# A change to a kernel

A Trainium2 kernel in Tile for eight cores. Each change is traced through the code before it is run; then its result is given, and at the end why.

## The inputs

From the reference program:

~~~python
kernel_name = 'mk_adj_resnorm_d2_adj_r2_e39ee8'
~~~

The reference program's inputs, by name, type and shape, before any split over the cores:

~~~text
x: bfloat16 [4096, 128]
adj: bfloat16 [4096, 4096]
L0_gnn_d_list: bfloat16 [3, 4096]
L0_gnn_weight: bfloat16 [128, 128]
L0_gnn_filt: bfloat16 [3, 4096]
L0_gnn_bias: bfloat16 [128]
L1_gnn_W_in: bfloat16 [128, 128]
L1_gnn_W_out: bfloat16 [128, 128]
~~~

## The kernel

This version passes the check below.

~~~python
import concourse.bass as bass
from concourse import mybir
from concourse.replica_groups import get_cc_xor_peer_info
from concourse.masks import make_identity
F32 = mybir.dt.float32
BF = mybir.dt.bfloat16
ACTF = mybir.ActivationFunctionType
ALU = mybir.AluOpType
AX = mybir.AxisListType
ET = mybir.EngineType
GROUPS = [list(range(8))]
EPS = 1e-5
def input_shard_spec():
    return {}
def kernel(tc, ins, outs):
    nc = tc.nc
    x, adj = ins["x"], ins["adj"]
    w0, wi, wo = ins["L0_gnn_weight"], ins["L1_gnn_W_in"], ins["L1_gnn_W_out"]
    dl, fl, bias = ins["L0_gnn_d_list"], ins["L0_gnn_filt"], ins["L0_gnn_bias"]
    out = outs[0]
    adj_own = adj.rearrange("(q c b a e) j -> c q b a e j", q=4, c=8, b=2, a=32, e=2)
    x_own = x.rearrange("(q c b a e) f -> c q a b (e f)", q=4, c=8, b=2, a=32, e=2)
    x_all = x.rearrange("(q w a e) f -> q a w (e f)", q=4, w=16, a=32, e=2)
    dl_own = dl.rearrange("r (q c s) -> c (r q) s", q=4, c=8)
    fl_own = fl.rearrange("r (q c s) -> c (r q) s", q=4, c=8)
    out_v = out.rearrange("(q c b a e) f -> b q a c (e f)", q=4, c=8, b=2, a=32, e=2)
    with (
        tc.sbuf_pool(name="sb", bufs=1) as sb,
        tc.sbuf_pool(name="tmp", bufs=3) as tmp,
        tc.psum_pool(name="ps", bufs=1) as ps,
    ):
        def bank(n, shape=(128, 512), dt=F32):
            return ps.tile(list(shape), dt, name=f"bank{n}", tag=f"bank{n}")
        L = [[sb.tile([128, 4, 512], BF, name=f"L{k}_{g}") for g in range(2)] for k in range(4)]
        fill = sb.tile([128, 512], BF, name="fill")
        AT = sb.tile([128, 16, 16, 32], F32, name="AT")
        AN = sb.tile([128, 4, 4096], BF, name="AN")
        X = sb.tile([128, 16, 258], BF, name="X")
        XO = sb.tile([128, 4, 128], BF, name="XO")
        Tm = [sb.tile([128, 128], BF, name=f"Tm{k}") for k in range(4)]
        Tall = [sb.tile([128, 8, 128], BF, name=f"Tall{k}") for k in range(4)]
        X1b = [sb.tile([128, 130], BF, name=f"X1b{k}") for k in range(4)]
        X1T = [sb.tile([128, 2, 128], BF, name=f"X1T{h}") for h in range(2)]
        Ym = [sb.tile([128, 2, 128], BF, name=f"Ym{h}") for h in range(2)]
        Yall = [sb.tile([128, 8, 2, 128], BF, name=f"Yall{h}") for h in range(2)]
        Qp = [sb.tile([128, 8, 130], BF, name=f"Qp{q}") for q in range(4)]
        Qall = [sb.tile([128, 8, 130], BF, name=f"Qall{q}") for q in range(4)]
        QT = sb.tile([128, 4, 4, 32], BF, name="QT")
        W0 = sb.tile([128, 128], BF, name="W0")
        WI = sb.tile([128, 128], BF, name="WI")
        WO = sb.tile([128, 128], BF, name="WO")
        BI = sb.tile([1, 128], BF, name="BI")
        ones1 = sb.tile([1, 128], BF, name="ones1")
        ones12 = sb.tile([12, 1], F32, name="ones12")
        ident = sb.tile([128, 128], BF, name="ident")
        D = sb.tile([12, 128], BF, name="D")
        FL = sb.tile([12, 128], BF, name="FL")
        V = sb.tile([12, 128], F32, name="V")
        V2 = sb.tile([12, 2, 2, 4, 32], F32, name="V2")
        M4 = sb.tile([12, 4], F32, name="M4")
        S = sb.tile([128, 4], F32, name="S")
        G = [sb.tile([128, 256], BF, name=f"G{h}") for h in range(2)]
        Z = [sb.tile([128, 128], F32, name=f"Z{k}") for k in range(4)]
        eps = sb.tile([128, 1], F32, name="eps")
        dmy = sb.tile([128, 1], F32, name="dmy")
        rdeg = sb.tile([128, 4], F32, name="rdeg")
        Fm = [sb.tile([128, 2, 128], BF, name=f"Fm{b}") for b in range(2)]
        Fall = [sb.tile([128, 8, 2, 128], BF, name=f"Fall{b}") for b in range(2)]
        Y = [sb.tile([128, 128], F32, name=f"Y{k}") for k in range(4)]
        ATb = AT[:].rearrange("p w k c -> p w (k c)").bitcast(BF).rearrange("p w (i e) -> p w e i", e=2)
        def recip_deg(dst, deg, n):
            z = tmp.tile([128, n], F32, name="z")
            g = tmp.tile([128, n], F32, name="g")
            nc.vector.tensor_scalar(out=z[:], in0=deg, scalar1=0.0, scalar2=None, op0=ALU.is_le)
            nc.vector.scalar_tensor_tensor(out=g[:], in0=deg, scalar=0.0, in1=z[:], op0=ALU.max, op1=ALU.add)
            nc.vector.reciprocal(out=dst, in_=g[:])
        def ln_stats(srcs):
            st = tmp.tile([128, 2, 6], F32, name="st")
            mv = tmp.tile([128, 2, 2], F32, name="mv")
            sd = tmp.tile([128, 2], F32, name="sd")
            for m in range(2):
                nc.vector.bn_stats(out=st[:, m, :], in_=srcs[m])
            for m in range(2):
                nc.vector.bn_aggr(out=mv[:, m, :], in_=st[:, m, :])
            nc.scalar.activation(out=sd[:], in_=mv[:, :, 1], func=ACTF.Sqrt, bias=eps[:])
            return mv, sd
        def ln_apply(srcs, dsts, mv, sd):
            rs = tmp.tile([128, 2], F32, name="rs")
            nm = tmp.tile([128, 1], F32, name="nm")
            nc.vector.reciprocal(out=rs[:], in_=sd[:])
            nc.vector.scalar_tensor_tensor(
                out=nm[:], in0=mv[:, 1, 0:1], scalar=-1.0, in1=rs[:, 1:2], op0=ALU.mult, op1=ALU.mult
            )
            nc.vector.tensor_scalar(
                out=dsts[0], in0=srcs[0], scalar1=mv[:, 0, 0:1], scalar2=rs[:, 0:1], op0=ALU.subtract, op1=ALU.mult
            )
            nc.scalar.activation(out=dsts[1], in_=srcs[1], func=ACTF.Identity, scale=rs[:, 1:2], bias=nm[:])
        for b in range(2):
            nc.gpsimd.memset(Fall[b][:], 0.0)
        with (
            tc.manual_schedule(engines={ET.PE, ET.DVE, ET.Activation, ET.SP, ET.Pool}),
            tc.collective(
                replica_groups=GROUPS,
                shared_outs=[t[:] for t in (*Tall, *Yall, *Qall, *Fall)],
                sems=14,
            ) as cc,
        ):
            sems = cc.sems
            n_sent = [0]
            def send(dst, src, **pattern):
                sem = sems[n_sent[0]]
                n_sent[0] += 1
                inc = cc.remote_dma_broadcast_einops(dst[:], src, remote_sem=sem, **pattern)
                cc.wait_inc(sem, inc, acquire=[dst[:]])
            nc.vector.memset(X[:, :, 0:1], 1.0)
            nc.vector.memset(X[:, :, 257:258], 1.0)
            nc.gpsimd.memset(fill[:], 0.0)
            def keep_warm(n, b):
                junk = bank(b)
                for _ in range(n):
                    nc.tensor.matmul(junk[:], lhsT=fill[:, 0:128], rhs=fill[:], start=True, stop=True)
            def to_rank0(arm, r):
                chip = arm.logical - arm.logical % 8
                return get_cc_xor_peer_info(chip + r, r, node_id_4=arm.node_id_4)
            def gather(dst, src):
                sem = sems[n_sent[0]]
                n_sent[0] += 1
                for arm in tc.SwitchCoreId([ET.Pool]):
                    me = arm.logical % 8
                    peer = to_rank0(arm, me)
                    cc.remote_dma(
                        dst[:, me],
                        src[:],
                        remote_sem=sem,
                        pid=peer.peer_pid,
                        routing_id=peer.peer_routing_id,
                        dma_engine_mask=peer.peer_dma_mask,
                    )
                    if me == 0:
                        inc = sum(to_rank0(arm, r).peer_dma_mask.bit_count() for r in range(8))
                        cc.wait_inc(sem, inc, acquire=[dst[:]])
            for q in range(3):
                nc.scalar.dma_start(out=X[32 * q : 32 * q + 32, :, 1:257], in_=x_all[q])
            pid_s = nc.sync.partition_id()
            nc.sync.dma_start(out=D[:], in_=dl_own[bass.ds(pid_s, 1)].rearrange("o r s -> (o r) s"))
            nc.sync.dma_start(out=FL[:], in_=fl_own[bass.ds(pid_s, 1)].rearrange("o r s -> (o r) s"))
            for k in range(4):
                for g in range(2):
                    for q in range(4):
                        j0 = 1024 * q + 512 * g
                        nc.sync.dma_start(
                            out=L[k][g][32 * q : 32 * q + 32, :, :],
                            in_=adj_own[bass.ds(pid_s, 1), :, k // 2, :, k % 2, j0 : j0 + 512].rearrange(
                                "o q a j -> a (o q) j"
                            ),
                        )
                if k == 0:
                    nc.sync.dma_start(out=X[96:128, :, 1:257], in_=x_all[3])
            def load_rows(h, b, q):
                nc.sync.dma_start(
                    out=AN[32 * q : 32 * q + 32, 2 * b : 2 * b + 2, 2048 * h : 2048 * h + 2048],
                    in_=adj_own[bass.ds(pid_s, 1), q, b, :, :, 2048 * h : 2048 * h + 2048].rearrange(
                        "o a e j -> (o a) e j"
                    ),
                )
            for q in range(3):
                load_rows(0, 0, q)
            make_identity(nc, ident[:])
            pid_g = nc.gpsimd.partition_id()
            for q in range(4):
                nc.gpsimd.dma_start(
                    out=XO[32 * q : 32 * q + 32, :, :].rearrange("p (b e) f -> p b (e f)", b=2),
                    in_=x_own[bass.ds(pid_g, 1), q].rearrange("o a b f -> (o a) b f"),
                )
            nc.gpsimd.dma_start(out=W0[:], in_=w0[:, :])
            nc.gpsimd.dma_start(out=BI[:], in_=bias[:].unsqueeze(0))
            nc.gpsimd.dma_start(out=WI[:], in_=wi[:, :])
            nc.gpsimd.dma_start(out=WO[:], in_=wo[:, :])
            nc.vector.memset(eps[:], EPS)
            nc.scalar.activation(out=dmy[:], in_=eps[:], func=ACTF.Sqrt, bias=eps[:])
            nc.vector.memset(ones1[:], 1.0)
            nc.vector.memset(ones12[:], 1.0)
            for k in range(4):
                nc.vector.memset(X1b[k][:, 128:130], 1.0)
            for q in range(4):
                nc.vector.memset(Qp[q][:, :, 129:130], 0.0)
            nc.vector.tensor_reduce(
                out=M4[:], in_=ident[0:12, 0:12].rearrange("p (r q) -> p q r", r=3), axis=AX.X, op=ALU.add
            )
            nc.vector.tensor_tensor(out=V[:], in0=D[:], in1=D[:], op=ALU.mult)
            nc.vector.tensor_tensor(out=V[:], in0=V[:], in1=FL[:], op=ALU.mult)
            for q in range(4):
                nc.vector.tensor_scalar(
                    out=V2[:, :, :, q, :],
                    in0=V[:].rearrange("p (b a e) -> p b e a", b=2, e=2),
                    scalar1=M4[:, q : q + 1],
                    scalar2=None,
                    op0=ALU.mult,
                )
            keep_warm(8, 4)
            sps = bank(2, (128, 4))
            for k in range(4):
                nc.tensor.matmul(
                    sps[:, k : k + 1],
                    lhsT=V2[:, k // 2, k % 2].rearrange("p q a -> p (q a)"),
                    rhs=ones12[:],
                    start=True,
                    stop=True,
                )
            nc.scalar.copy(out=S[:], in_=sps[:])
            keep_warm(6, 4)
            def row_degree(k, acc):
                dg = tmp.tile([128, 1], F32, name="dg")
                nc.vector.tensor_reduce(
                    out=dg[:],
                    in_=acc[:, 0:258].rearrange("p (t s) -> p s t", s=129)[:, 0, :],
                    axis=AX.X,
                    op=ALU.add,
                )
                recip_deg(rdeg[:, k : k + 1], dg[:], 1)
            ups = [None, None]
            n_mm = [0, 0]
            def pass2(k, lo, hi, cores=range(8)):
                h = lo // 256
                if ups[h] is None:
                    ups[h] = bank(2 + 2 * h, (128, 256))
                for c in cores:
                    nc.tensor.matmul(
                        ups[h][:, lo - 256 * h : hi - 256 * h],
                        lhsT=Tall[k][:, c, :],
                        rhs=ATb[:, 2 * c + k // 2, k % 2, lo:hi],
                        start=(n_mm[h] == 0),
                        stop=(k == 3 and c == 7),
                        skip_group_check=True,
                    )
                    n_mm[h] += 1
            def pass1(k, acc, w0, w1):
                for w in range(w0, w1):
                    for e in range(2):
                        nc.tensor.matmul(
                            acc[:, e : e + 129],
                            lhsT=ATb[:, w, e, 128 * k : 128 * k + 128],
                            rhs=X[:, w, 129 * e : 129 * e + 129],
                            skip_group_check=True,
                            start=(w == 0 and e == 0),
                            stop=(w == 15 and e == 1),
                        )
            acc = None
            zps = [bank(n, (128, 128)) for n in (3, 5, 6, 7)]
            for k in range(4):
                for wq in range(4):
                    nc.vector.transpose(
                        out=AT[:, 4 * wq : 4 * wq + 4, 4 * k : 4 * k + 4, :].rearrange("p w k c -> p k w c"),
                        in_=L[k][wq // 2][:, :, 256 * (wq % 2) : 256 * (wq % 2) + 256]
                        .bitcast(F32)
                        .rearrange("p q (w a) -> p q w a", a=32),
                    )
                if k:
                    row_degree(k - 1, acc)
                acc = bank(k % 2)
                pass1(k, acc, 0, 8)
                if k == 2:
                    pass2(0, 0, 256)
                elif k == 3:
                    pass2(1, 256, 384)
                pass1(k, acc, 8, 16)
                if k == 0:
                    for m in range(4):
                        nc.tensor.matmul(zps[m][:], lhsT=ident[:], rhs=XO[:, m, :], start=True, stop=False)
                        nc.tensor.matmul(zps[m][:], lhsT=ones1[:], rhs=BI[:], start=False, stop=False)
                    keep_warm(3, 4)
                elif k == 1:
                    keep_warm(2, 4)
                elif k == 2:
                    pass2(0, 256, 384)
                    pass2(1, 0, 256)
                nc.scalar.activation(out=Tm[k][:], in_=acc[:, 1:129], func=ACTF.Copy, scale=S[:, k : k + 1])
                send(Tall[k], Tm[k][:], repeat="R p f -> S p R f")
            nc.scalar.copy(out=AN[96:128, 0, 0:1], in_=Tm[3][96:128, 0:1])
            load_rows(0, 0, 3)
            for q in range(4):
                load_rows(0, 1, q)
            for b in range(2):
                for q in range(4):
                    load_rows(1, b, q)
            row_degree(3, acc)
            pass2(0, 384, 512)
            pass2(1, 384, 512)
            pass2(2, 0, 256)
            pass2(2, 256, 512)
            pass2(3, 0, 256)
            def add_update(h):
                nc.scalar.copy(out=G[h][:], in_=ups[h][:])
                for m in range(2):
                    nc.tensor.matmul(
                        zps[2 * h + m][:], lhsT=G[h][:, 128 * m : 128 * m + 128], rhs=W0[:], start=False, stop=True
                    )
            zs = [[zps[2 * h + m][:] for m in range(2)] for h in range(2)]
            x1s = [[X1b[2 * h + m][:, 0:128] for m in range(2)] for h in range(2)]
            pass2(3, 256, 512, range(5))
            add_update(0)
            pass2(3, 256, 512, range(5, 8))
            st = ln_stats(zs[0])
            add_update(1)
            ln_apply(zs[0], x1s[0], *st)
            def p3out(units, ks):
                for k in ks:
                    for q, c0, t in units:
                        for c in range(c0, min(c0 + 3, 8)):
                            nc.tensor.matmul(
                                t[:, c - c0, :],
                                lhsT=AN[:, k, 1024 * q + 128 * c : 1024 * q + 128 * c + 128],
                                rhs=X1b[k][:, 0:129],
                                start=(k == 0 and c == c0),
                                stop=(k == 3),
                                skip_group_check=True,
                            )
            def p3out_units(q):
                return [
                    (q, c0, bank(n, (128, 3, 129)))
                    for c0, n in zip((0, 3, 6), ((0, 1, 2), (5, 4, 6), (0, 1, 2), (3, 7, 5))[q])
                ]
            def p3out_send(units):
                for q, c0, t in units:
                    n = min(3, 8 - c0)
                    if c0 == 3:
                        nc.vector.tensor_copy(out=Qp[q][:, c0 : c0 + n, 0:129], in_=t[:, 0:n, :])
                    else:
                        nc.scalar.copy(out=Qp[q][:, c0 : c0 + n, 0:129], in_=t[:, 0:n, :])
                send(Qall[q], Qp[q][:], rearrange="R p S f -> S p R f")
            def y_transpose(h):
                tp = bank(3 + 4 * h, (128, 2, 128), BF)
                for m in range(2):
                    nc.tensor.transpose(tp[:, m, :], X1b[2 * h + m][:, 0:128], ident[:])
                if h:
                    nc.vector.tensor_copy(out=X1T[h][:], in_=tp[:])
                else:
                    nc.scalar.copy(out=X1T[h][:], in_=tp[:])
            def y_send(h):
                yp = bank(3 + 4 * h, (128, 2, 128))
                for m in range(2):
                    nc.tensor.matmul(yp[:, m, :], lhsT=X1T[h][:, m, :], rhs=WI[:], start=True, stop=True)
                if h:
                    nc.vector.tensor_copy(out=Ym[h][:], in_=yp[:])
                else:
                    nc.scalar.copy(out=Ym[h][:], in_=yp[:])
                send(Yall[h], Ym[h][:], repeat="R p k f -> S p R k f")
            y_transpose(0)
            ln_apply(zs[1], x1s[1], *ln_stats(zs[1]))
            u0 = p3out_units(0)
            p3out(u0, (0, 1))
            y_send(0)
            u1 = p3out_units(1)
            p3out(u1[:1], (0, 1))
            y_transpose(1)
            p3out(u0, (2, 3))
            p3out_send(u0)
            y_send(1)
            p3out(u1[:1], (2, 3))
            p3out(u1[1:], range(4))
            p3out_send(u1)
            u2 = p3out_units(2)
            p3out(u2, range(4))
            p3out_send(u2)
            qs = sb.tile([128, 4, 129], F32, name="qs")
            qn = sb.tile([128, 4, 128], BF, name="qn")
            def qsum(q):
                nc.vector.tensor_reduce(
                    out=qs[:, q, :], in_=Qall[q][:, :, 0:129].rearrange("p r f -> p f r"), axis=AX.X, op=ALU.add
                )
            def qscale(q0):
                rc = tmp.tile([128, 2], F32, name="rc")
                recip_deg(rc[:], qs[:, q0 : q0 + 2, 128], 2)
                for q in (q0, q0 + 1):
                    nc.vector.tensor_scalar(
                        out=qn[:, q, :], in0=qs[:, q, 0:128], scalar1=rc[:, q - q0 : q - q0 + 1], scalar2=None, op0=ALU.mult
                    )
            qsum(0)
            u3 = p3out_units(3)
            p3out(u3, range(4))
            p3out_send(u3)
            accs = {}
            def p3in(k, lo=0, hi=4):
                if lo == 0:
                    accs[k] = bank((4, 6, 0, 1)[k], (128, 128))
                acc = accs[k]
                n = 8 * lo
                for k2 in range(lo, hi):
                    for c in range(8):
                        nc.tensor.matmul(
                            acc[:],
                            lhsT=ATb[:, 2 * c + k2 // 2, k2 % 2, 128 * k : 128 * k + 128],
                            rhs=Yall[k2 // 2][:, c, k2 % 2, :],
                            start=(n == 0),
                            stop=(n == 31),
                        )
                        n += 1
                if hi < 4:
                    return
                nc.scalar.activation(out=Z[k][:], in_=acc[:], func=ACTF.Copy, scale=rdeg[:, k : k + 1])
            def qtrans(q):
                tq = bank((2, 3, 7, 2)[q], (128, 128), BF)
                nc.tensor.transpose(tq[:], qn[:, q, :], ident[:])
                nc.scalar.copy(
                    out=QT[:, :, q, :].rearrange("f (b e) a -> f b e a", b=2),
                    in_=tq[:].rearrange("f (b a e) -> f b e a", b=2, e=2),
                )
            def tail_sum(h):
                op = bank((5, 3)[h], (128, 2, 128))
                for m in range(2):
                    nc.tensor.matmul(
                        op[:, m, :],
                        lhsT=ident[:],
                        rhs=X1b[2 * h + m][:, 0:128],
                        start=(m == 0),
                        stop=False,
                        skip_group_check=True,
                    )
                for m in range(2):
                    nc.tensor.matmul(
                        op[:, m, :],
                        lhsT=QT[:, 2 * h + m].rearrange("f q a -> f (q a)"),
                        rhs=WO[:],
                        start=False,
                        stop=True,
                        skip_group_check=True,
                    )
                for m in range(2):
                    k = 2 * h + m
                    nc.vector.tensor_tensor(out=Y[k][:], in0=Z[k][:], in1=op[:, m, :], op=ALU.add)
                return [Y[2 * h + m][:] for m in range(2)]
            def tail_out(h, ys, stats):
                ln_apply(ys, [Fm[h][:, m, :] for m in range(2)], *stats)
                gather(Fall[h], Fm[h])
            qsum(1)
            qscale(0)
            qsum(2)
            qsum(3)
            qscale(2)
            p3in(0)
            p3in(1)
            p3in(2)
            qtrans(0)
            p3in(3, 0, 2)
            for q in range(1, 4):
                qtrans(q)
            ys0 = tail_sum(0)
            st0 = ln_stats(ys0)
            p3in(3, 2, 4)
            tail_out(0, ys0, st0)
            ys1 = tail_sum(1)
            tail_out(1, ys1, ln_stats(ys1))
            for h in range(2):
                for q in range(4):
                    (nc.scalar if h and q % 2 else nc.sync).dma_start(
                        out=out_v[h, q], in_=Fall[h][32 * q : 32 * q + 32, :, :, :].rearrange("p c e f -> p c (e f)")
                    )
~~~

## The check

Each version is built for the chip and then run in the instruction-level simulator with its race detector on. The run must end, and the outputs must be finite and agree with the reference within bounds. A version can fail by a data race, a semaphore race, a deadlock, NaN or inf, wrong values, a read of memory that it has not written, or a refusal by the build. The simulator fills memory that was never written with NaN and refuses most reads of bytes that still belong to an earlier tile. Tile gives a tile its slot at its first write; tiles of one tag take their slots in the order in which the code first writes them, while other ready work may be reordered; a deadlock over slots is found when the kernel is built.

## Change 1, to the kernel above

~~~diff
--- before.py
+++ after.py
@@ -1,3 +1,4 @@
+from contextlib import ExitStack
 import concourse.bass as bass
 from concourse import mybir
 from concourse.replica_groups import get_cc_xor_peer_info
@@ -60,7 +61,6 @@
         M4 = sb.tile([12, 4], F32, name="M4")
         S = sb.tile([128, 4], F32, name="S")
         G = [sb.tile([128, 256], BF, name=f"G{h}") for h in range(2)]
-        Z = [sb.tile([128, 128], F32, name=f"Z{k}") for k in range(4)]
         eps = sb.tile([128, 1], F32, name="eps")
         dmy = sb.tile([128, 1], F32, name="dmy")
         rdeg = sb.tile([128, 4], F32, name="rdeg")
@@ -95,16 +95,25 @@
                 out=dsts[0], in0=srcs[0], scalar1=mv[:, 0, 0:1], scalar2=rs[:, 0:1], op0=ALU.subtract, op1=ALU.mult
             )
             nc.scalar.activation(out=dsts[1], in_=srcs[1], func=ACTF.Identity, scale=rs[:, 1:2], bias=nm[:])
-        for b in range(2):
-            nc.gpsimd.memset(Fall[b][:], 0.0)
-        with (
-            tc.manual_schedule(engines={ET.PE, ET.DVE, ET.Activation, ET.SP, ET.Pool}),
-            tc.collective(
-                replica_groups=GROUPS,
-                shared_outs=[t[:] for t in (*Tall, *Yall, *Qall, *Fall)],
-                sems=14,
-            ) as cc,
-        ):
+        with ExitStack() as stack:
+            stack.enter_context(
+                tc.manual_schedule(engines={ET.PE, ET.DVE, ET.Activation, ET.SP, ET.Pool})
+            )
+            nc.vector.memset(X[:, :, 0:1], 1.0)
+            nc.vector.memset(X[:, :, 257:258], 1.0)
+            nc.vector.memset(eps[:], EPS)
+            for q in range(3):
+                nc.scalar.dma_start(out=X[32 * q : 32 * q + 32, :, 1:257], in_=x_all[q])
+            nc.gpsimd.memset(fill[:], 0.0)
+            for b in range(2):
+                nc.vector.memset(Fall[b][:], 0.0)
+            cc = stack.enter_context(
+                tc.collective(
+                    replica_groups=GROUPS,
+                    shared_outs=[t[:] for t in (*Tall, *Yall, *Qall, *Fall)],
+                    sems=14,
+                )
+            )
             sems = cc.sems
             n_sent = [0]
             def send(dst, src, **pattern):
@@ -112,9 +121,6 @@
                 n_sent[0] += 1
                 inc = cc.remote_dma_broadcast_einops(dst[:], src, remote_sem=sem, **pattern)
                 cc.wait_inc(sem, inc, acquire=[dst[:]])
-            nc.vector.memset(X[:, :, 0:1], 1.0)
-            nc.vector.memset(X[:, :, 257:258], 1.0)
-            nc.gpsimd.memset(fill[:], 0.0)
             def keep_warm(n, b):
                 junk = bank(b)
                 for _ in range(n):
@@ -139,23 +145,27 @@
                     if me == 0:
                         inc = sum(to_rank0(arm, r).peer_dma_mask.bit_count() for r in range(8))
                         cc.wait_inc(sem, inc, acquire=[dst[:]])
-            for q in range(3):
-                nc.scalar.dma_start(out=X[32 * q : 32 * q + 32, :, 1:257], in_=x_all[q])
             pid_s = nc.sync.partition_id()
             nc.sync.dma_start(out=D[:], in_=dl_own[bass.ds(pid_s, 1)].rearrange("o r s -> (o r) s"))
             nc.sync.dma_start(out=FL[:], in_=fl_own[bass.ds(pid_s, 1)].rearrange("o r s -> (o r) s"))
-            for k in range(4):
+            pid_a = nc.scalar.partition_id()
+            def load_cols(k, g):
+                eng, pid = (nc.scalar, pid_a) if g and k < 3 else (nc.sync, pid_s)
+                for q in range(4):
+                    j0 = 1024 * q + 512 * g
+                    eng.dma_start(
+                        out=L[k][g][32 * q : 32 * q + 32, :, :],
+                        in_=adj_own[bass.ds(pid, 1), :, k // 2, :, k % 2, j0 : j0 + 512].rearrange(
+                            "o q a j -> a (o q) j"
+                        ),
+                    )
+            load_cols(0, 0)
+            load_cols(0, 1)
+            nc.sync.dma_start(out=X[96:128, :, 1:257], in_=x_all[3])
+            nc.scalar.activation(out=dmy[:], in_=eps[:], func=ACTF.Sqrt, bias=eps[:])
+            for k in (1, 2, 3):
                 for g in range(2):
-                    for q in range(4):
-                        j0 = 1024 * q + 512 * g
-                        nc.sync.dma_start(
-                            out=L[k][g][32 * q : 32 * q + 32, :, :],
-                            in_=adj_own[bass.ds(pid_s, 1), :, k // 2, :, k % 2, j0 : j0 + 512].rearrange(
-                                "o q a j -> a (o q) j"
-                            ),
-                        )
-                if k == 0:
-                    nc.sync.dma_start(out=X[96:128, :, 1:257], in_=x_all[3])
+                    load_cols(k, g)
             def load_rows(h, b, q):
                 nc.sync.dma_start(
                     out=AN[32 * q : 32 * q + 32, 2 * b : 2 * b + 2, 2048 * h : 2048 * h + 2048],
@@ -163,7 +173,7 @@
                         "o a e j -> (o a) e j"
                     ),
                 )
-            for q in range(3):
+            for q in range(4):
                 load_rows(0, 0, q)
             make_identity(nc, ident[:])
             pid_g = nc.gpsimd.partition_id()
@@ -176,8 +186,6 @@
             nc.gpsimd.dma_start(out=BI[:], in_=bias[:].unsqueeze(0))
             nc.gpsimd.dma_start(out=WI[:], in_=wi[:, :])
             nc.gpsimd.dma_start(out=WO[:], in_=wo[:, :])
-            nc.vector.memset(eps[:], EPS)
-            nc.scalar.activation(out=dmy[:], in_=eps[:], func=ACTF.Sqrt, bias=eps[:])
             nc.vector.memset(ones1[:], 1.0)
             nc.vector.memset(ones12[:], 1.0)
             for k in range(4):
@@ -262,7 +270,7 @@
                 if k == 2:
                     pass2(0, 0, 256)
                 elif k == 3:
-                    pass2(1, 256, 384)
+                    pass2(1, 0, 128)
                 pass1(k, acc, 8, 16)
                 if k == 0:
                     for m in range(4):
@@ -273,19 +281,18 @@
                     keep_warm(2, 4)
                 elif k == 2:
                     pass2(0, 256, 384)
-                    pass2(1, 0, 256)
                 nc.scalar.activation(out=Tm[k][:], in_=acc[:, 1:129], func=ACTF.Copy, scale=S[:, k : k + 1])
                 send(Tall[k], Tm[k][:], repeat="R p f -> S p R f")
-            nc.scalar.copy(out=AN[96:128, 0, 0:1], in_=Tm[3][96:128, 0:1])
-            load_rows(0, 0, 3)
+            nc.scalar.copy(out=AN[0:32, 2, 0:1], in_=Tm[3][0:32, 0:1])
             for q in range(4):
                 load_rows(0, 1, q)
             for b in range(2):
                 for q in range(4):
                     load_rows(1, b, q)
             row_degree(3, acc)
+            pass2(1, 128, 256)
             pass2(0, 384, 512)
-            pass2(1, 384, 512)
+            pass2(1, 256, 512)
             pass2(2, 0, 256)
             pass2(2, 256, 512)
             pass2(3, 0, 256)
@@ -395,9 +402,6 @@
                             stop=(n == 31),
                         )
                         n += 1
-                if hi < 4:
-                    return
-                nc.scalar.activation(out=Z[k][:], in_=acc[:], func=ACTF.Copy, scale=rdeg[:, k : k + 1])
             def qtrans(q):
                 tq = bank((2, 3, 7, 2)[q], (128, 128), BF)
                 nc.tensor.transpose(tq[:], qn[:, q, :], ident[:])
@@ -405,33 +409,54 @@
                     out=QT[:, :, q, :].rearrange("f (b e) a -> f b e a", b=2),
                     in_=tq[:].rearrange("f (b a e) -> f b e a", b=2, e=2),
                 )
-            def tail_sum(h):
-                op = bank((5, 3)[h], (128, 2, 128))
-                for m in range(2):
+            op = bank(5, (128, 4, 128))
+            Y1 = sb.tile([128, 4, 128], F32, name="Y1")
+            def tail_keep():
+                for k in range(4):
                     nc.tensor.matmul(
-                        op[:, m, :],
+                        op[:, k, :],
                         lhsT=ident[:],
-                        rhs=X1b[2 * h + m][:, 0:128],
-                        start=(m == 0),
+                        rhs=X1b[k][:, 0:128],
+                        start=(k == 0),
                         stop=False,
                         skip_group_check=True,
                     )
-                for m in range(2):
+            def tail_sum():
+                for k in range(4):
                     nc.tensor.matmul(
-                        op[:, m, :],
-                        lhsT=QT[:, 2 * h + m].rearrange("f q a -> f (q a)"),
+                        op[:, k, :],
+                        lhsT=QT[:, k].rearrange("f q a -> f (q a)"),
                         rhs=WO[:],
                         start=False,
                         stop=True,
                         skip_group_check=True,
                     )
-                for m in range(2):
-                    k = 2 * h + m
-                    nc.vector.tensor_tensor(out=Y[k][:], in0=Z[k][:], in1=op[:, m, :], op=ALU.add)
-                return [Y[2 * h + m][:] for m in range(2)]
-            def tail_out(h, ys, stats):
-                ln_apply(ys, [Fm[h][:, m, :] for m in range(2)], *stats)
-                gather(Fall[h], Fm[h])
+                nc.scalar.copy(out=Y1[:], in_=op[:])
+            def tail_ln(ks):
+                n = len(ks)
+                st = tmp.tile([128, n, 6], F32, name=f"tst{n}")
+                mv = tmp.tile([128, n, 2], F32, name=f"tmv{n}")
+                sd = tmp.tile([128, n], F32, name=f"tsd{n}")
+                rs = tmp.tile([128, n], F32, name=f"trs{n}")
+                for k in ks:
+                    nc.vector.scalar_tensor_tensor(
+                        out=Y[k][:], in0=accs[k][:], scalar=rdeg[:, k : k + 1], in1=Y1[:, k, :], op0=ALU.mult, op1=ALU.add
+                    )
+                for m, k in enumerate(ks):
+                    nc.vector.bn_stats(out=st[:, m, :], in_=Y[k][:])
+                for m in range(n):
+                    nc.vector.bn_aggr(out=mv[:, m, :], in_=st[:, m, :])
+                nc.scalar.activation(out=sd[:], in_=mv[:, :, 1], func=ACTF.Sqrt, bias=eps[:])
+                nc.vector.reciprocal(out=rs[:], in_=sd[:])
+                for m, k in enumerate(ks):
+                    nc.vector.tensor_scalar(
+                        out=Fm[k // 2][:, k % 2, :],
+                        in0=Y[k][:],
+                        scalar1=mv[:, m, 0:1],
+                        scalar2=rs[:, m : m + 1],
+                        op0=ALU.subtract,
+                        op1=ALU.mult,
+                    )
             qsum(1)
             qscale(0)
             qsum(2)
@@ -439,17 +464,17 @@
             qscale(2)
             p3in(0)
             p3in(1)
+            tail_keep()
             p3in(2)
-            qtrans(0)
+            for q in range(4):
+                qtrans(q)
             p3in(3, 0, 2)
-            for q in range(1, 4):
-                qtrans(q)
-            ys0 = tail_sum(0)
-            st0 = ln_stats(ys0)
+            tail_sum()
             p3in(3, 2, 4)
-            tail_out(0, ys0, st0)
-            ys1 = tail_sum(1)
-            tail_out(1, ys1, ln_stats(ys1))
+            tail_ln((0, 1, 2))
+            gather(Fall[0], Fm[0])
+            tail_ln((3,))
+            gather(Fall[1], Fm[1])
             for h in range(2):
                 for q in range(4):
                     (nc.scalar if h and q % 2 else nc.sync).dma_start(
~~~

### Trace

1. The diff, in order.
- `ExitStack` import. `Z` removed.
- `manual_schedule` is entered first. The memsets of `X` columns, `eps`, `fill` and `Fall` and three `X` loads follow. `tc.collective` is entered after them. The `Fall` memset moves from Pool to DVE.
- `load_cols(k, g)` puts the `L[k][1]` loads for k<3 on ACT with `pid_a`. The `dmy` Sqrt moves behind the k=0 loads.
- `load_rows(0, 0, 3)` becomes early. The gating copy now writes `AN[0:32, 2, 0:1]`.
- `pass2` for k=1 is split as 0:128, 128:256, 256:512 (banks 2 and 4).
- `p3in` loses the Z evacuation. `op` is one tile of bank 5, shape (128,4,128). `Y1` is new, along with `tail_keep`, `tail_ln` and tmp tags `tst/tmv/tsd/trs` with 3 or 1; `tail_sum` loses its argument.
- The final order changes: `qtrans` 0–3 run together, then two `tail_ln` calls, each followed by a gather.

2. Can a peer write `Fall` before its zero fill? The fill is `nc.vector.memset(Fall[b][:], 0.0)`, traced before `stack.enter_context(tc.collective(... shared_outs=[... *Fall]))`. The tiles are named to the collective, so its readiness has the DVE write as a tracked earlier access. How `tc.collective` builds its signal is not printed. Peers write `Fall` only in `gather`, after `Tall`, `Yall` and `Qall` exchanges that need this rank's own sends. On ranks other than 0 the zeros are what the output DMA reads, and they are still written. Exit order of the stack is collective, then schedule, as with the nested `with`.

3. Are the early names defined before use? `X`, `eps`, `fill` and `Fall` are allocated above. `dmy` reads `eps`, whose DVE memset comes earlier; a tracked dependency orders ACT behind it. `pid_a` is made before `load_cols` is called. Each engine uses its own register: `(nc.scalar, pid_a) if g and k < 3 else (nc.sync, pid_s)`.

4. Is every `L` byte still loaded? First trip k=0, g=0: SP, j0 = 0, 1024, 2048, 3072. k=0, g=1: ACT, j0 = 512, 1536, 2560, 3584. Middle k=2, g=1: ACT. Last k=3, g=1: SP. That is 32 loads, each to 32 partitions × 4 × 512, matching the former set. ACT already issued `X` loads, and the Trainium skill's DMA page counts both SP and ACT as HWDGE; these are plain copies. No load on ACT depends on a later ACT instruction, so its queue cannot block itself.

5. Does the gating copy leave garbage in `AN`? ACT writes `AN[0:32, 2, 0:1]` from `Tm[3][0:32, 0:1]`. The next load, `load_rows(0, 1, 0)`, writes partitions 0:32, rows 2:4, columns 0:2048, covering those bytes. It is traced after the copy, so it waits for it. `load_rows(0, 0, 3)` writes partitions 96:128, rows 0:2, now without a wait and once only. Every quarter of `AN` appears once: (0,0,0..3), (0,1,0..3), (1,0..1,0..3).

6. Does the new `pass2` order lose or double a product? Bank 2 (h=0): k=0 columns 0:256 with `start` on c=0 only. At c=0 all 256 columns are written, so each later matmul adds. Then k=1 0:128 (inside k=3), then 128:256, then k=2 and k=3. Each k is complete.
Bank 4 (h=1): the first matmul is k=0 256:384 with start, which clears the whole bank's bits. k=0 384:512 then finds clear bits at c=0 and overwrites, adding for c=1..7. k=1 256:512 follows and adds everywhere. Complete.
The operand of `pass2(1, 0, 128)` is `ATb[..., 1, 0:128]`, the i range written by the k=0 transposes (4 blocks of 32). `Tall[1]` was sent after k=1. Neither is in the future, so PE cannot be stuck behind its own queue.

7. Do the longer-lived `accs` clash with anything? `p3in` banks are 4, 6, 0, 1; `qtrans` uses 2, 3, 7, 2; `op` uses 5. No later tile takes 4, 6, 0 or 1. Bank 4 was last u1's c0=3 unit, bank 6 u1's c0=6, banks 0 and 1 u2's; all are evacuated by `p3out_send`. Bank 5 was u3's c0=6 unit, whose ACT copy is traced before `tail_keep`, the first write of `op`. The tile call for `op` comes after u3's, and first writes are in the same order. `qtrans(3)` reuses bank 2 after the ACT copy of `qtrans(0)`, which needs nothing from PE beyond that transpose.

8. Is one bank enough for four groups? `op` is 4×128×4 = 2048 bytes, exactly a bank. `tail_keep`: k=0 has start and clears all bits; k=1,2,3 write clear columns, hence overwrite. `tail_sum` then adds `QT[:, k]` @ `WO` for k=0..3 without start. PE writes land in issue order, and the Trainium skill's PSUM page allows several disjoint-column groups with `first_mm` on the first only. The matmuls between go to banks 0, 2, 3, 7 and 1, so no clear hits bank 5.

9. Bank collisions at the tail? While PE fills bank 1 in `p3in(3, 2, 4)`, ACT reads bank 5 (`Y1`) and DVE may read 4, 6, 0. All different. `tail_ln((3,))` reads bank 1 after n=31. ACT is the only reader of bank 5, behind the last `tail_sum` matmul.

10. Is the fused operation legal and equal? `in0=accs[k]` is the only PSUM tensor; `in1=Y1` and `rdeg` are SBUF, all fp32, all starting at partition 0. It gives acc·rdeg + (X1 + Q·WO), formerly Z + op. `rdeg` columns 0..3 come from `row_degree`, the last after the k loop. No two SBUF tensor inputs start in different quadrants.

11. Layer norm indices. ks=(0,1,2): m equals k, destinations `Fm[0][0]`, `Fm[0][1]`, `Fm[1][0]`. ks=(3,): m=0, destination `Fm[1][1]`. `mv[:, :, 1]` is [128,3] or [128,1], matching `sd`. Subtract mean, multiply by the reciprocal of the root. Each element of `st`, `mv`, `sd` and `rs` read was written for that m. `gather(Fall[0])` reads complete `Fm[0]`; `gather(Fall[1])` is issued after both halves of `Fm[1]`.

12. Queue cycles at the end? PE: p3in 0, 1, keep, p3in 2, qtrans 0–3, p3in(3,0,2), sum, rest. ACT: four QT copies, `Y1`, Sqrt. DVE: qsum and qscale, then tail. Each waits only on earlier entries elsewhere. `tail_keep` needs only `ident`, `X1b` and bank 5. On rank 0, Pool waits in the first gather for peers, whose first gather needs nothing from rank 0's second. Semaphores used: 4+2+4+2 = 12 of 14, in the same order.

13. Space: `Z` frees 4×512 bytes, `Y1` takes 2048, and the new tmp tiles are tens of bytes each. Growth is small.

14. Weighing: no fault was found. The riskiest new access is the DVE zero fill of `Fall` against remote writes, closed by `shared_outs=[... *Fall]` entered after it, with the builder's signal itself unseen. Next is `op` sharing bank 5, closed by `start=(k == 0)`. The forecast is that the version should pass.

Verdict before the run: it passes the check (chance of passing: 84 in 100).

### Result

The version deadlocked.

~~~text
concourse.bass_interp.DeadlockException: Deadlock detected!
Tile Y1_166 (needed by I-978, InstTensorScalarPtr from kernel.py::442) is waiting for a slot of tag 'Y1' (without tag= or offset=, a tile's tag is its name) of pool 'sb' (bufs=1); all of that tag's slots are held by Y1_800.
If the tiles on a line above must be live at the same time, raise bufs= for their tag or give some of them another tag.
Core 0, ins I-979, InstTensorScalarPtr from kernel.py::442 deadlocked waiting for instruction I-978, InstTensorScalarPtr from kernel.py::442 to start in instruction I-979
Core 0, ins I-980, InstBNStats from kernel.py::446 deadlocked waiting for instruction I-979, InstTensorScalarPtr from kernel.py::442 to start in instruction I-980
Core 0, ins I-981, InstBNStats from kernel.py::446 deadlocked waiting for instruction I-978, InstTensorScalarPtr from kernel.py::442 to complete in instruction I-981
Core 0, ins I-981, InstBNStats from kernel.py::446 deadlocked waiting for instruction I-980, InstBNStats from kernel.py::446 to start in instruction I-981
Core 0, ins I-982, InstBNStats from kernel.py::446 deadlocked waiting for instruction I-981, InstBNStats from kernel.py::446 to start in instruction I-982
Core 0, ins I-983, InstBNStatsAggregate from kernel.py::448 deadlocked waiting for instruction I-980, InstBNStats from kernel.py::446 to complete in instruction I-983
Core 0, ins I-983, InstBNStatsAggregate from kernel.py::448 deadlocked waiting for instruction I-982, InstBNStats from kernel.py::446 to start in instruction I-983
Core 0, ins I-984, InstBNStatsAggregate from kernel.py::448 deadlocked waiti
~~~

## Trying a fix

The message says that `Y1_166`, needed by I-978 at line 442, waits for the one slot of tag `Y1` in pool `sb`, held by `Y1_800`. The list `Y` names its tiles `name=f"Y{k}"`, so `Y[1]` already has tag `Y1`. The change added another tile with `name="Y1"`. `nc.scalar.copy(out=Y1[:], in_=op[:])` writes the new tile first and takes the slot. In `tail_ln((0, 1, 2))` the write of `Y[1]` for k=1, likely I-978, needs that slot while reading `Y1[:, k, :]`; k=2 and k=3 read it later. The slot cannot become free. The printed I-979 to I-984 lines queue behind it; the message is cut there. Both tiles must live together, so the new one needs a slot of its own, here through its own tag. Renaming it leaves the `Y` list alone. No other new name repeats one in its pool.

~~~diff
--- before.py
+++ after.py
@@ -411,5 +411,5 @@
                 )
             op = bank(5, (128, 4, 128))
-            Y1 = sb.tile([128, 4, 128], F32, name="Y1")
+            Y1 = sb.tile([128, 4, 128], F32, name="resid_sum")
             def tail_keep():
                 for k in range(4):
~~~

Tag `resid_sum` is used nowhere else, so the copy out of `op` and the write of `Y[1]` get separate slots. Tag `Y1` shrinks back to 512 bytes and the new one takes 2048; the pool's tiles total roughly 170 KiB per partition, below the usable 208 KiB. The remaining risk is a fault that the deadlock hid, in the `Fall` fill placed before the collective or in the shared bank 5. The bank rotation and the accumulation order recount clean. Chance of passing: 90 in 100.

The patched version passed the check.

The patched version passed, so separate slots end the deadlock and no second fault showed; it was not run on a chip. The patch cures the fault, adds no order and gives up no part of the change. The pass does not prove the moved `Fall` fill or the shared bank 5 alone. The forecast's "roughly 170 KiB" is loose: the tiles of `sb` come to about 165 KiB per partition.

## Why change 1 failed

A tile without `tag=` or `offset=` takes its name as its tag, a rule that the message itself states. With `bufs=1` two tiles of one tag can exist only one after the other, in the order of their first writes: the second gets the slot once every use of the first is done. Here `Y[1]` is the second, although its `tile()` call comes first, and its first write is itself a reader of the first. Before the change only `Y[1]` used that name in `sb`, so the slot had no rival.

On a chip. The build stops while the instructions are being ordered, so no program exists and nothing reaches a chip.

The trace in hindsight. Step 1 wrote "`Y1` is new" and no later step expanded `name=f"Y{k}"`. The Python variable is new, but the tag is not. Both lines are printed.

Step 12 is the false step that decides the case. "Each waits only on earlier entries elsewhere" considered data dependencies and queues but not the slots of `sb`. Listing first writes by tag would have shown the clash. Its remark that "On rank 0, Pool waits in the first gather for peers" is false too, though it plays no part in this deadlock: `cc.wait_inc` as called here only declares the coming count and holds no engine; on rank 0 only the later accesses to `Fall[0]`, the output DMAs, and the end of the kernel wait for it.

Step 13 is wrong too. "`Y1` takes 2048" assumes a separate slot; as written, the shared slot grows from 512 to 2048 bytes, by 1536. In the patched version the new tile does take 2048 bytes of its own. Step 7 made the slot check, but for the PSUM banks only. Step 14's "no fault was found" rests on these steps.

To carry over. When a change adds a tile to a pool, expand every f-string name and compare the tags. Tiles may share a tag, but if more of them than `bufs` must live at once, the build deadlocks. With `bufs=1`, order the tiles of a tag by their first writes, and check that each one's first write comes after the last use of the one before.
